# A change to a kernel

A Trainium2 kernel in raw Bass. Each change is traced through the code before it is run; then its result is given, and at the end why.

## The inputs

From the reference program:

~~~python
kernel_name = 'mk_early_fusion_d2_tok_img256_r4_885d6a'
~~~

The reference program's inputs, by name, type and shape:

~~~text
x: float32 [32, 3, 224, 224]
txt: float32 [32, 77, 64]
L0_tok_W: float32 [64, 768]
L0_tok_b: float32 [64]
L0_attn_Lambda_re: float32 [64]
L0_attn_Lambda_im: float32 [64]
L0_attn_P_re: float32 [64]
L0_attn_P_im: float32 [64]
L0_attn_Q_re: float32 [64]
L0_attn_Q_im: float32 [64]
L0_attn_B_re: float32 [64]
L0_attn_B_im: float32 [64]
L0_attn_C_re: float32 [64, 64]
L0_attn_C_im: float32 [64, 64]
L0_attn_step: float32 [1]
L0_attn_D: float32 [1]
L0_attn_W_fc: float32 [64, 64]
L0_attn_b_fc: float32 [64]
L0_attn_ln_g: float32 [64]
L0_attn_ln_b: float32 [64]
L0_ffn_router_w: float32 [8, 64]
L0_ffn_w1: float32 [8, 682, 64]
L0_ffn_w2: float32 [8, 64, 682]
L0_ffn_w3: float32 [8, 682, 64]
L1_attn_w_itr_att: float32 [192]
L1_attn_w1: float32 [128, 64]
L1_attn_w2: float32 [128, 64]
L1_attn_w3: float32 [128, 64]
L1_attn_b1: float32 [64]
L1_attn_b2: float32 [64]
L1_attn_b3: float32 [64]
L1_ffn_Wq_pk: float32 [64, 512]
L1_ffn_pk_keys: float32 [2, 64, 8, 32]
L1_ffn_Wq: float32 [64, 512]
L1_ffn_keys_table: float32 [32768, 64]
L1_ffn_values_table: float32 [32768, 64]
L1_ffn_Wo: float32 [512, 64]
~~~

## The kernel

This version passes the check below. Parts that the changes do not touch are left out, as marked.

~~~python
from contextlib import ExitStack
import concourse.bass as bass
from concourse import mybir
from concourse.alu_op_type import AluOpType as ALU
F32 = mybir.dt.float32
F32R = mybir.dt.float32r
ACT = mybir.ActivationFunctionType
AX = mybir.AxisListType
NB = 32
C = 64
NIMG = 196
TOK = 273
NTXT = TOK - NIMG
CP = 91
# ... lines 15 to 20 stand in the diff
    def __init__(self, nc, stage):
        self.nc, self.stage, self.ctx, self.sems = nc, stage, ExitStack(), []
    def __enter__(self):
        return self
    def __exit__(self, *a):
        done = self.ctx.__exit__(*a)
        self.nc.clear_and_free_semaphores(self.sems)
        self.nc.all_engine_barrier()
        return done
    def sb(self, name, shape, dt=F32):
        return self.ctx.enter_context(self.nc.sbuf_tensor(f"{self.stage}_{name}", shape, dt))
    def ps(self, name, shape, dt=F32):
        return self.ctx.enter_context(self.nc.psum_tensor(f"{self.stage}_{name}", shape, dt))
    def sem(self, name):
        self.sems.append(self.nc.alloc_semaphore(name=f"{self.stage}_{name}"))
        return self.sems[-1]
    def pool_dma_sem(self, name):
        return self.program.enter_context(self.nc.semaphore(f"{self.stage}_{name}"))
    def block(self):
        return self.ctx.enter_context(self.nc.Block())
class Chain:
    def __init__(self, eng, sem, i=0, per=0, done=0):
        self.eng, self.sem, self.i, self.per, self.n = eng, sem, i, per, done
    def step(self, ins):
        self.n += 1
        ins.then_inc(self.sem, 1)
    def sync(self):
        self.eng.wait_ge(self.sem, self.i * self.per + self.n)
    def link(self, ins):
        self.step(ins)
        self.sync()
    def close(self):
# ... lines 53 to 62 stand in the diff
        self.vector_stats(ch, x, j)
        self.vector_var(ch, j)
        self.vector_scale(ch, x, out, j, s)
    def vector_stats(self, ch, x, j):
        for c in range(CH):
            ch.step(self.nc.vector.bn_stats(self.stats[:, j, c, :], x[:, c, :]))
    def vector_var(self, ch, j):
        nc, stats, mv = self.nc, self.stats[:, j], self.mv[:, j]
        ch.sync()
        ch.eng.sem_inc(self.held, 1)
        for c in range(CH):
            ch.step(nc.vector.bn_aggr(mv[:, c, :], stats[:, c, :]))
        ch.sync()
        ch.link(nc.vector.tensor_scalar(mv[:, :, 1], mv[:, :, 1], LN_EPS, None, ALU.add))
        ch.eng.sem_inc(self.var_ready, 1)
    def vector_scale(self, ch, x, out, j, s):
        nc, mv = self.nc, self.mv[:, j]
        ch.eng.wait_ge(self.root_ready, s + 1)
        ch.link(nc.vector.reciprocal(mv[:, :, 1], mv[:, :, 1]))
        for c in range(CH):
            ch.step(nc.vector.tensor_scalar(out[:, c, :], x[:, c, :], mv[:, c, 0:1], mv[:, c, 1:2],
                                            ALU.subtract, ALU.mult))
        ch.sync()
    def scalar(self, act, j, s):
        act.wait_ge(self.var_ready, s + 1)
        sd = self.mv[:, j, :, 1]
# ... lines 89 to 109 stand in the diff
        h_ready = m.sem("h_ready")
# ... lines 111 to 157 stand in the diff
                                                   ident[0:CP, 0:CP])
# ... lines 159 to 209 stand in the diff
    with Mem(nc, "ssm") as m:
        par = m.sb("par", [128, 8])
        cq = m.sb("cq", [128, 2, C + 1])
        tanr = m.sb("tanr", [128, TOK])
        tanc = m.sb("tanc", [CP, CH])
        dft = m.sb("dft", [CP, CH, 2, TOK])
        g2 = m.sb("g2", [128, 6])
        den = m.sb("den", [128, TOK])
        q = m.sb("q", [128, TOK])
        V = m.sb("V", [128, TOK])
        dim = m.sb("dim", [128, TOK])
        R = m.sb("R", [128, 2, 2, C + 1])
        kk = m.sb("kk", [CP, CH, 2, 2, C + 1])
        w = m.sb("w", [CP, CH, 12])
        y = m.sb("y", [CP, CH, 2, C])
        at = m.sb("at", [CP, CH, 2, C])
        kr = m.sb("kr", [C, TOK + CP])
        ps = [m.ps(f"ps{c}", [CP, 512]) for c in range(CH)]
        psk = m.ps("psk", [C, 512])
        loaded, sums, turned, done, stored, dve = (m.sem(n) for n in
                                                   ("loaded", "sums", "turned", "done", "stored", "dve"))
# ... lines 231 to 234 left out
        def _(sp):
            for t, n in ((par, "par"), (cq, "cq"), (tanr, "tanr"), (tanc, "tanc"), (dft, "dft")):
                sp.dma_start(t[:], d[n]).then_inc(loaded, 16)
            sp.wait_ge(done, 1)
            sp.dma_start(d["krev"], kr[:]).then_inc(stored, 16)
            sp.wait_ge(stored, 16)
        @block.vector
        def _(v):
            ch = Chain(v, dve)
            tt, ts, stt = nc.vector.tensor_tensor, nc.vector.tensor_scalar, nc.vector.scalar_tensor_tensor
            v.wait_ge(loaded, 80)
            ch.step(nc.vector.memset(kr[:], 0.0))
            ch.link(ts(g2[:, 0:1], par[:, 6:7], 1e-6, None, ALU.max))
            ch.link(nc.vector.reciprocal(g2[:, 1:2], g2[:, 0:1]))
            ch.link(ts(g2[:, 1:2], g2[:, 1:2], 2.0, None, ALU.mult))
            ch.link(ts(dim[:], tanr[:], g2[:, 1:2], par[:, 1:2], ALU.mult, ALU.subtract))
# ... lines 251 to 253 left out
            ch.link(nc.vector.reciprocal(den[:], den[:]))
# ... lines 255 to 258 left out
            for z in range(2):
# ... lines 260 to 265 left out
                ch.link(tt(R[:, z, 0, :], R[:, z, 0, :], q[:, 0:C + 1], ALU.subtract))
# ... lines 267 to 269 left out
            for c in range(CH):
                ch.link(nc.vector.tensor_copy(kk[:, c].rearrange("p a b c -> p (a b c)"),
                                              ps[c][:, 0:4 * (C + 1)]))
            k10r, k10i = kk[:, :, 0, 0, C], kk[:, :, 0, 1, C]
            k11r, k11i = kk[:, :, 1, 0, C], kk[:, :, 1, 1, C]
            W = [w[:, :, n] for n in range(12)]
            ch.link(ts(W[0], k11r, 1.0, None, ALU.add))
            ch.step(tt(W[1], W[0], W[0], ALU.mult))
            ch.step(tt(W[2], k11i, k11i, ALU.mult))
            ch.sync()
            ch.link(tt(W[1], W[1], W[2], ALU.add))
            ch.step(nc.vector.reciprocal(W[3], W[1]))
            ch.step(tt(W[4], k10r, W[0], ALU.mult))
            ch.step(tt(W[5], k10i, k11i, ALU.mult))
            ch.step(tt(W[6], k10i, W[0], ALU.mult))
            ch.step(tt(W[7], k10r, k11i, ALU.mult))
            ch.sync()
            ch.step(tt(W[4], W[4], W[5], ALU.add))
            ch.step(tt(W[6], W[6], W[7], ALU.subtract))
            ch.sync()
            ch.step(tt(W[8], W[4], W[3], ALU.mult))
            ch.step(tt(W[9], W[6], W[3], ALU.mult))
            ch.sync()
            ch.step(ts(W[10], W[8], -1.0, None, ALU.mult))
            ch.step(ts(W[11], W[9], -1.0, None, ALU.mult))
# ... lines 295 to 313 left out
        def _(pe):
            pe.wait_ge(made, 1)
            for c in range(CH):
                last = nc.tensor.matmul(ps[c][:, 0:4 * (C + 1)], V[:, c * CP:(c + 1) * CP],
# ... lines 318 to 325 left out
def stage_conv(nc, d):
    with Mem(nc, "conv") as m:
# ... lines 328 to 332 left out
        ps = [m.ps(f"ps{j}", [NB, 512]) for j in range(8)]
        x_in = m.sem("x_in")
        toep_in = [m.sem(f"toep_in{g}") for g in range(NG)]
        summed, taken, stored = m.sem("summed"), m.sem("taken"), [m.pool_dma_sem(f"stored{j}") for j in range(2)]
# ... lines 337 to 339 left out
        def _(sp):
            sp.dma_start(x[:], d["xn"].rearrange("b p c e -> p b c e")).then_inc(x_in, 16)
# ... lines 342 to 347 left out
        def _(pe):
            pe.wait_ge(x_in, 16)
            for h in range(C):
                if h % G == 0:
                    pe.wait_ge(toep_in[h // G], 16)
                if h >= 8:
                    pe.wait_ge(taken, h - 7)
                for c in range(CH):
                    last = nc.tensor.matmul(ps[h % 8][:, 0:TOK - c * CP], x[:, :, c, h],
# ... lines 357 to 359 left out
        def _(act):
            for h in range(C):
                g, k = h // G, h % G
                act.wait_ge(summed, h + 1)
                if k == 0 and g >= 2:
                    act.wait_ge(stored[g % 2], g // 2 * 16)
                nc.scalar.activation(y[:, g % 2, k, :], ps[h % 8][:, 0:TOK][:, ::-1], ACT.Copy).then_inc(taken, 1)
        @block.gpsimd
        def _(g_):
            for g in range(NG):
                g_.wait_ge(taken, (g + 1) * G)
                g_.dma_start(d["conv"][:, g * G:(g + 1) * G, :], y[:, g % 2]).then_inc(stored[g % 2], 16)
            for j in range(2):
                g_.wait_ge(stored[j], NG // 2 * 16)
class Tail:
    def __init__(self, nc, m, d, held, ident, names, depth=2):
        self.nc, self.d, self.held, self.ident, self.names, self.depth = nc, d, held, ident, names, depth
        self.h = m.sb("new_h", [CP, depth, CH, C])
        self.x = m.sb("new_x", [CP, depth, CH, C])
        self.xT = m.sb("new_xT", [C, depth, TOK])
        self.ps = m.ps("ps_new_xT", [C, 512])
        self.h_ready = m.sem("new_h_ready")
        self.normed = m.sem("normed")
        self.x_turned = m.sem("x_turned")
# ... lines 384 to 390 stand in the diff
    def vector(self, ch, j, s):
        ch.eng.sem_inc(self.h_ready, 1)
        self.norm.vector(ch, self.h[:, j], self.x[:, j], j, s)
        ch.eng.sem_inc(self.normed, 1)
    def tensor_start(self, pe):
        pe.sem_inc(self.x_turned, self.depth)
    def tensor(self, pe, j, s):
        pe.wait_ge(self.normed, s + 1)
        pe.wait_ge(self.xT_ready, s + 1)
        pe.sem_inc(self.held, 1)
        for c in range(CH):
            last = self.nc.tensor.transpose(self.ps[:, c * CP:(c + 1) * CP], self.x[:, j, c, :],
                                            self.ident[0:CP, 0:CP])
        last.then_inc(self.x_turned, 1)
    def scalar_start(self, act):
        act.sem_inc(self.xT_ready, 1)
    def scalar(self, act, j, s):
        act.wait_ge(self.x_turned, s + (self.depth + 1))
        act.wait_ge(self.out_free, s + 1)
        self.nc.scalar.activation(self.xT[:, j], self.ps[:, 0:TOK], ACT.Copy).then_inc(self.xT_ready, 1)
    def store(self, g, j, s):
        hn, xn, xTn = self.names
        g.wait_ge(self.normed, s + 1)
        g.sem_inc(self.held, 1)
        g.dma_start(self.d[hn][s], self.h[:, j]).then_inc(self.stored[j], 16)
        if xn:
            g.dma_start(self.d[xn][s], self.x[:, j]).then_inc(self.stored[j], 16)
        g.wait_ge(self.xT_ready, s + 2)
        g.sem_inc(self.held, 1)
        g.dma_start(self.d[xTn][s], self.xT[:, j]).then_inc(self.stored[j], 16)
    def free(self, g, j, i):
        kinds = 3 if self.names[1] else 2
# ... lines 423 to 433 stand in the diff
        ident = m.sb("ident", [128, 128])
# ... lines 435 to 467 stand in the diff
                    sp.dma_start(xT[:, j], d["xnT"][s]).then_inc(loaded[j], 16)
# ... lines 469 to 531 stand in the diff
E = 8
HID = 682
HT = 114
NT = 6
GB = 8
def stage_gates(nc, d):
    with Mem(nc, "gates") as m:
        G3 = GB * CH
        ident = m.sb("ident", [128, 128])
        router = m.sb("router", [C, E])
        x = m.sb("x", [C, 2, GB, TOK])
        top = m.sb("top", [CP, G3, 8])
        logit = m.sb("logit", [CP, G3, E])
        ex = m.sb("ex", [CP, G3, E])
        mask = m.sb("mask", [CP, G3, E])
        gate = m.sb("gate", [CP, 2, G3, E])
        s1 = m.sb("s1", [CP, G3])
        gT = m.sb("gT", [E, 2, GB, TOK])
        ps_l = [m.ps(f"ps_l{j}", [CP, 512]) for j in range(2)]
        ps_t = [m.ps(f"ps_t{k}", [E, 512]) for k in range(4)]
        held = m.sem("held")
        consts_in = m.sem("consts_in")
        loaded = [m.sem(f"loaded{j}") for j in range(2)]
        routed, lifted, ex_ready, gate_ready, turned, copied, blocks_turned, dve = (m.sem(n) for n in (
            "routed", "lifted", "ex_ready", "gate_ready", "turned", "copied", "blocks_turned", "dve"))
        stored = [m.pool_dma_sem(f"stored{j}") for j in range(2)]
        out_free = m.sem("out_free")
        block = m.block()
        @block.sync
        def _(sp):
            sp.dma_start(ident[:], d["ident"]).then_inc(consts_in, 16)
            sp.dma_start(router[:], d["routerT"]).then_inc(consts_in, 16)
            with sp.Fori(0, NB // GB // 2) as i:
                for j in range(2):
                    sp.wait_ge(routed, i * 2 + (j + 1))
                    for k in range(GB):
                        sp.dma_start(x[:, j, k], d["x1T"][i * (2 * GB) + (j * GB + k)]).then_inc(loaded[j], 16)
        @block.tensor
        def _(pe):
            pe.sem_inc(routed, 2)
            pe.wait_ge(consts_in, 32)
            def route(b, i, j):
                pe.wait_ge(loaded[j], i * (16 * GB) + 16 * GB)
# ... lines 575 to 582 left out
            with pe.Fori(0, NB // GB // 2) as i:
                for j in range(2):
                    route(i * 2 + j, i, j)
                for j in range(2):
                    b = i * 2 + j
                    pe.wait_ge(gate_ready, b + 1)
                    for k in range(GB):
                        pe.wait_ge(copied, b * GB + (k + 1))
                        pe.sem_inc(held, 1)
                        for c in range(CH):
                            last = nc.tensor.transpose(ps_t[k % 4][:, c * CP:(c + 1) * CP],
                                                       gate[:, j, k * CH + c, :], ident[0:CP, 0:CP])
                        last.then_inc(turned, 1)
        @block.scalar
        def _(act):
            act.sem_inc(copied, 4)
            act.sem_inc(blocks_turned, 2)
            with act.Fori(0, NB // GB // 2) as i:
# ... lines 601 to 603 left out
                for j in range(2):
                    act.wait_ge(out_free, i * 2 + (j + 1))
                    for k in range(GB):
                        act.wait_ge(turned, i * (2 * GB) + (j * GB + k + 1))
                        nc.scalar.activation(gT[:, j, k], ps_t[k % 4][:, 0:TOK], ACT.Copy).then_inc(copied, 1)
                    act.sem_inc(blocks_turned, 1)
        @block.vector
        def _(v):
# ... lines 612 to 614 left out
            with v.Fori(0, NB // GB // 2) as i:
                ch = Chain(v, dve, i, 2 * (1 + G3 + 10))
                for j in range(2):
# ... lines 618 to 624 left out
                    ch.link(tt(logit[:], logit[:], wide(top[:, :, 0]), ALU.subtract))
# ... lines 626 to 629 left out
                    ch.link(nc.vector.reciprocal(s1[:], s1[:]))
# ... lines 631 to 634 left out
                    ch.link(nc.vector.reciprocal(s1[:], s1[:]))
# ... lines 636 to 639 left out
        def _(g):
            g.sem_inc(out_free, 2)
            with g.Fori(0, NB // GB // 2) as i:
                for j in range(2):
                    for k in range(GB):
                        g.wait_ge(copied, i * (2 * GB) + (j * GB + k + 5))
                        g.sem_inc(held, 1)
                        g.dma_start(d["gates"][i * (2 * GB) + (j * GB + k)].rearrange("q h t -> (q h) t"), gT[:, j, k]).then_inc(stored[j], 16)
                for j in range(2):
                    g.wait_ge(stored[j], i * (16 * GB) + 16 * GB)
                    g.sem_inc(out_free, 1)
def stage_experts(nc, d):
    with Mem(nc, "moe") as m:
# ... lines 653 to 655 left out
        ident = m.sb("ident", [128, 128])
# ... lines 657 to 663 left out
        hin = m.sb("hin", [CP, 2, CH, C])
# ... lines 665 to 669 left out
        ps1 = [m.ps(f"ps1{k}", [HT, 512]) for k in range(2)]
        ps3 = [m.ps(f"ps3{k}", [HT, 512]) for k in range(2)]
        psy = [m.ps(f"psy{k}", [128, 512]) for k in range(2)]
        psg = m.ps("psg", [128, 512])
        held = m.sem("held")
# ... lines 675 to 683 left out
        tail = Tail(nc, m, d, held, ident, ("h2", "x2", "x2T"))
# ... lines 685 to 688 left out
        def samples(eng, sample, end):
            sample(0, 0, 0, False)
            sample(0, 1, 1, True)
            with eng.Fori(1, NB // 2) as i:
# ... lines 693 to 696 left out
        def _(sp):
            sp.dma_start(ident[:], d["ident"]).then_inc(weights_in, 16)
# ... lines 699 to 706 left out
            with sp.Fori(0, NB // 2) as i:
                for j in range(2):
                    s = i * 2 + j
                    sp.wait_ge(X_ready, s + 1)
                    for half in range(2):
                        sp.dma_start(x[half * C:half * C + C, j], d["x1T"][s]).then_inc(x_in[j], 16)
                    sp.wait_ge(acc_taken, s + 1)
                    sp.dma_start(hin[:, j], d["h1"][s]).then_inc(rest_in[j], 16)
# ... lines 715 to 719 left out
        def _(pe):
# ... lines 721 to 723 left out
            def up(s, j, n):
                e, t = place(n)
                cols = slice(t * HT, (t + 1) * HT)
                for k, ps, free, off in ((0, ps1, sg_ready, 1), (1, ps3, hh_ready, 3)):
                    pe.wait_ge(free, s * TILES + (n + off))
                    nc.tensor.matmul(ps[n % 2][:, 0:TOK + 1], high[k][:, e, cols], X[:, j], start=True, stop=False)
                    nc.tensor.matmul(ps[n % 2][:, 0:TOK + 1], low[k][:, e, cols], X[:, j], start=False, stop=True)\
# ... lines 731 to 741 left out
            def turn_sums(s, j):
# ... lines 743 to 745 left out
                for c in range(CH):
                    last = nc.tensor.transpose(psg[0:CP, c * 128:(c + 1) * 128],
                                               acc[:, j, c * CP:(c + 1) * CP], ident[:, :])
# ... lines 749 to 768 left out
        def _(act):
# ... lines 770 to 775 left out
            def sample(i, j, s, behind):
                for n in range(TILES):
# ... lines 778 to 780 left out
                    if behind and n == 14:
                        tail.norm.scalar(act, 1 - j, s - 1)
                    if behind and n == 27:
                        tail.scalar(act, 1 - j, s - 1)
            def end(s, j):
                tail.norm.scalar(act, j, s)
# ... lines 787 to 789 left out
        def _(v):
            tt = nc.vector.tensor_tensor
            for e in range(E):
                for k in range(2):
                    v.wait_ge(high_ready, 2 * e + k + 1)
                    tt(low[k][:, e], raw[:, e % RAW, k], high[k][:, e].bitcast(F32), ALU.subtract).then_inc(split, 1)
# ... lines 796 to 800 left out
            def take(s, j, q, part):
                ch = Chain(v, dve_y, s, 2 * Q - 1, done=max(2 * q - 1 + part, 0))
# ... lines 803 to 816 left out
            def add(s, j, half):
                both = psg[0:CP, 0:CH * 128].rearrange("p (c h e) -> p c h e", c=CH, h=2)
                if half == 0:
                    chains["t"] = Chain(v, dve_t, s, 2 + Norm.STEPS)
                    v.wait_ge(acc_turned, s + 1)
                    tail.vector_begin(v, s)
                    chains["t"].step(tt(tail.h[:, j], both[:, :, 0, :], hin[:, j], ALU.add))
                else:
# ... lines 825 to 827 left out
                    v.sem_inc(tail.h_ready, 1)
            def scale(s, j):
                tail.norm.vector_scale(chains["t"], tail.h[:, j], tail.x[:, j], j, s)
                v.sem_inc(tail.normed, 1)
                chains["t"].close()
            def sample(i, j, s, behind):
                v.wait_ge(rest_in[j], i * 48 + 48)
                for n in range(TILES):
# ... lines 836 to 844 left out
                    if behind and n == 10:
                        tail.norm.vector_stats(chains["t"], tail.h[:, 1 - j], 1 - j)
                    if behind and n == 11:
                        tail.norm.vector_var(chains["t"], 1 - j)
# ... lines 849 to 852 left out
            def end(s, j):
# ... lines 854 to 857 left out
                tail.norm.vector_stats(chains["t"], tail.h[:, j], j)
                tail.norm.vector_var(chains["t"], j)
# ... lines 860 to 862 left out
        def _(g):
            nc.gpsimd.memset(X[:].bitcast(F32), 0.0).then_inc(x_high, 1)
            g.sem_inc(tail.out_free, 2)
            g.sem_inc(X_ready, 2)
            g.wait_ge(x_high, 1)
            def sample(i, j, s, behind):
# ... lines 869 to 875 left out
                nc.gpsimd.tensor_tensor(X[C:128, j, 0:TOK], x[C:128, j], X[C:128, j, 0:TOK].bitcast(F32),
                                        ALU.subtract).then_inc(X_ready, 1)
                g.wait_ge(X_ready, s + 3)
                if not first:
                    tail.store(g, j, s - 2)
                    tail.free(g, j, i - 1)
            def end(s, j):
                for j in range(2):
                    tail.store(g, j, NB - 2 + j)
                    tail.free(g, j, NB // 2 - 1)
            samples(g, sample, end)
def stage_pairs(nc, d):
    with Mem(nc, "pair") as m:
        K1 = C + 1
        IN = 4
        ident = m.sb("ident", [128, 128])
# ... lines 892 to 894 left out
        xT = m.sb("xT", [K1, IN, TOK])
        x = m.sb("x", [CP, IN, CH, C])
        hin = m.sb("hin", [CP, IN, CH, C])
# ... lines 898 to 907 left out
        psA = [m.ps(f"psA{c}", [CP, 512]) for c in range(CH)]
        psT = [m.ps(f"psT{c}", [CP, 512]) for c in range(CH)]
        psL = m.ps("psL", [K1, 512])
        held = m.sem("held")
        weights_in = m.sem("weights_in")
        loaded = [m.sem(f"loaded{b}") for b in range(IN)]
        (taken, ones, left_done, left_ready, A_done, max_ready, ex_ready, probs_ready, probs_turned, AT_ready,
         it_done, it_ready, gates_done, gates_ready, mixed) = (m.sem(n) for n in (
             "taken", "ones", "left_done", "left_ready", "A_done", "max_ready", "ex_ready", "probs_ready",
             "probs_turned", "AT_ready", "it_done", "it_ready", "gates_done", "gates_ready", "mixed"))
        dve_f, dve_b, dve_v, dve_t = (m.sem(n) for n in ("dve_f", "dve_b", "dve_v", "dve_t"))
        tail = Tail(nc, m, d, held, ident, ("h3", None, "x3T"), depth=IN)
        block = m.block()
        chunk = lambda c: slice(c * CP, (c + 1) * CP)
        def samples(eng, front, body, end):
# ... lines 923 to 925 left out
            with eng.Fori(0, NB // IN - 1) as i:
# ... lines 927 to 932 left out
        def _(sp):
            for a, n in ((ident, "ident"), (mix, "pair_mix"), (wtop, "pair_top"), (wbot, "pair_bot")):
                sp.dma_start(a[:], d[n]).then_inc(weights_in, 16)
            with sp.Fori(0, NB // IN) as i:
                for b in range(IN):
                    s = i * IN + b
                    sp.wait_ge(taken, s + 1)
                    sp.dma_start(xT[0:C, b], d["x2T"][s]).then_inc(loaded[b], 16)
                    sp.dma_start(x[:, b], d["x2"][s]).then_inc(loaded[b], 16)
                    sp.dma_start(hin[:, b], d["h2"][s]).then_inc(loaded[b], 16)
        @block.tensor
        def _(pe):
# ... lines 945 to 947 left out
            def left(s, b, g):
                pe.wait_ge(loaded[b], g * 48 + 48)
                pe.wait_ge(it_ready, s + 1)
                pe.sem_inc(held, 1)
                nc.tensor.matmul(psL[:, 0:TOK], mix[:], xT[:, b], start=True, stop=True).then_inc(left_done, 1)
            def scores(s, b):
                pe.wait_ge(left_ready, s + 1)
                pe.wait_ge(ex_ready, s + 1)
                for c in range(CH):
                    last = nc.tensor.matmul(psA[c][:, 0:TOK], L[:, chunk(c)], xT[:, b], start=True, stop=True)
# ... lines 958 to 961 left out
            def body(s, b, g, lag):
# ... lines 963 to 968 left out
                for jc in range(CH):
                    for c in range(CH):
                        last = nc.tensor.transpose(psT[jc][:, chunk(c)], ex[:, b % 2, c, chunk(jc)],
                                                   ident[0:CP, 0:CP])
# ... lines 973 to 984 left out
                for c in range(CH):
                    nc.tensor.matmul(psT[c][:, 0:3 * C], xT[:, b, chunk(c)], wtop[:], start=True, stop=False)
# ... lines 987 to 993 left out
        def _(act):
# ... lines 995 to 1010 left out
            def body(s, b, g, lag):
# ... lines 1012 to 1029 left out
                if lag:
                    tail.norm.scalar(act, (b + 1) % 2, s - 1)
                    nc.scalar.activation(spare[:, 0:1], spare[:, 1:2], ACT.Exp)
            def end():
                tail.norm.scalar(act, (NB - 1) % 2, NB - 1)
# ... lines 1035 to 1038 left out
        def _(v):
            tt, ts = nc.vector.tensor_tensor, nc.vector.tensor_scalar
            nc.vector.memset(spare[:], 0.0)
            nc.vector.memset(xT[C:K1], 1.0).then_inc(ones, 1)
            v.sem_inc(taken, IN)
# ... lines 1044 to 1046 left out
            def maxima(s, j):
                chains["f"] = ch = Chain(v, dve_f, s, 3 + 1 + 1 + 3)
# ... lines 1049 to 1054 left out
            def probs(s, j):
                ch = chains["f"]
                v.wait_ge(ex_ready, s + 2)
                ch.link(nc.vector.reciprocal(sm[:, j], sm[:, j]))
# ... lines 1059 to 1063 left out
            def combine(s, b):
                ch = Chain(v, dve_b, s, 5)
                v.wait_ge(gates_ready, s + 2)
                tail.vector_begin(v, s)
# ... lines 1068 to 1071 left out
                ch.link(tt(t1[:], t1[:], hin[:, b], ALU.add))
# ... lines 1073 to 1075 left out
                v.sem_inc(taken, 1)
# ... lines 1077 to 1088 left out
            def begin_norm(s, b):
                ch = Chain(v, dve_v, s, 2 * CH + 1)
                tail.norm.vector_stats(ch, tail.h[:, b], b % 2)
                tail.norm.vector_var(ch, b % 2)
                ch.close()
            def end_norm(s, b):
                ch = Chain(v, dve_t, s, CH + 1)
                tail.norm.vector_scale(ch, tail.h[:, b], tail.x[:, b], b % 2, s)
                ch.close()
                v.sem_inc(tail.normed, 1)
            samples(v, front, body, lambda: end_norm(NB - 1, (NB - 1) % IN))
        @block.gpsimd
        def _(g):
            g.sem_inc(tail.out_free, IN)
            with g.Fori(0, NB // IN) as i:
                for b in range(IN):
                    tail.store(g, b, i * IN + b)
                    tail.free(g, b, i)
HEADS = 8
NK = 64
# ... lines 1109 to 1119 left out
DVE_AT = {"lists": ((3, 7, 8), (9, 10, 11), (12, 13, 14)), "best": (17, 18, 19), "size": 15, "cut": 20,
          "lower": 21, "norm": (25, 26), "low": 27,
          "scale": (4, 5, 6), "max": (15, 16, 16), "max_done": 17, "c_norm": 22, "add": (28, 29, 30)}
def stage_keys(nc, d):
    with Mem(nc, "keys") as m:
        wq = m.sb("wq", [DK, 2, HEADS, C])
        keys = m.sb("keys", [DK, 2, HEADS, NK])
        both = m.sb("both", [C, HEADS, 2, NK])
# ... lines 1128 to 1130 left out
        ps = [m.ps(f"ps{k}", [C, 4, 2, NK]) for k in range(2)]
        pst = [m.ps(f"pst{k}", [128, 4, 128]) for k in range(4)]
        loaded, done, copied, stored, scaled = (m.sem(n) for n in ("loaded", "done", "copied", "stored", "scaled"))
# ... lines 1134 to 1136 left out
        taken = [m.sem(f"taken{k}") for k in range(2)]
        stored_table = [m.pool_dma_sem(f"stored_table{j}") for j in range(2)]
# ... lines 1139 to 1141 left out
        def _(sp):
            sp.dma_start(wq[:], d["wq_pk"]).then_inc(loaded, 16)
            sp.dma_start(keys[:], d["pk_keys"]).then_inc(loaded, 16)
            sp.dma_start(proj[:], d["head_proj"]).then_inc(loaded, 16)
# ... lines 1146 to 1150 left out
            sp.dma_start(d["score_w"].rearrange("h c k -> c h k"),
                         both[:].rearrange("c h p k -> c h (p k)")).then_inc(stored, 16)
            sp.wait_ge(stored, 16)
        @block.tensor
        def _(pe):
            pe.wait_ge(loaded, 48)
            for h in range(HEADS):
                for p in range(2):
                    last = nc.tensor.matmul(ps[h // 4][:, h % 4, p, :], wq[:, p, h, :], keys[:, p, h, :],
# ... lines 1160 to 1163 left out
            for h in range(HEADS):
                pe.wait_ge(raw_in[h % 2], h // 2 * 16 + 16)
                for g in range(QUADS):
                    at = h * QUADS + g
                    if at >= 4:
                        pe.wait_ge(taken[at % 2], at // 2 - 1)
# ... lines 1170 to 1173 left out
        def take(eng, which, copy):
            for h in range(HEADS):
                if h >= 2:
                    eng.wait_ge(new_out[h % 2], h // 2 * 16)
                for g in range(which, QUADS, 2):
                    at = h * QUADS + g
                    eng.wait_ge(projected, at + 1)
                    copy(new[:, h % 2, 4 * g:4 * g + 4], pst[at % 4][:]).then_inc(taken[which], 1)
        @block.scalar
        def _(act):
            for k in range(2):
                act.wait_ge(done, k + 1)
                nc.scalar.activation(both[:, 4 * k:4 * k + 4], ps[k][:], ACT.Copy).then_inc(copied, 1)
            take(act, 0, lambda out, in_: nc.scalar.activation(out, in_, ACT.Copy))
        @block.vector
        def _(v):
            v.wait_ge(loaded, 48)
# ... lines 1191 to 1193 left out
        def _(g_):
            for h in range(HEADS):
                for k in range(2):
                    g_.wait_ge(taken[k], (h + 1) * QUADS // 2)
                g_.dma_start(d["table"][h], new[:, h % 2]).then_inc(stored_table[h % 2], 16)
                g_.wait_ge(stored_table[h % 2], h // 2 * 16 + 16)
                g_.sem_inc(new_out[h % 2], 16)
def stage_memory(nc, d):
    with Mem(nc, "mem") as m:
        ident = m.sb("ident", [128, 128])
# ... lines 1204 to 1212 left out
        S = m.sb("S", [CP, CH, 2 * NK])
# ... lines 1214 to 1239 left out
        held = m.sem("held")
# ... lines 1241 to 1257 left out
        stored = m.sem("stored")
# ... lines 1259 to 1279 left out
        def _(sp):
# ... lines 1281 to 1304 left out
            sp.dma_start(d["out"].rearrange("b (c p) e -> p b c e", p=CP), acc[:]).then_inc(stored, 16)
            sp.wait_ge(stored, 16)
# ... lines 1307 to 1773 left out
~~~

## The check

Each version is built for the chip and then run in the instruction-level simulator with its race detector on. The run must end, and the outputs must be finite and agree with the reference within bounds. A version can fail by a data race, a semaphore race, a deadlock, NaN or inf, wrong values, a read of memory that it has not written, or a refusal by the build. The simulator fills memory that was never written with NaN and refuses most reads of bytes that still belong to an earlier tile.

## Change 1, to the kernel above

~~~diff
--- before.py
+++ after.py
@@ -15,6 +15,7 @@
 CH = 3
 KT = 6
 LN_EPS = 1e-5
+W = 4
 STAGE = 9
 class Mem:
     program = None
@@ -53,10 +54,10 @@
         assert self.n == self.per, (self.n, self.per)
 class Norm:
     STEPS = 11
-    def __init__(self, nc, m, held, name="norm"):
+    def __init__(self, nc, m, held, name="norm", depth=2):
         self.nc, self.held = nc, held
-        self.stats = m.sb(f"{name}_stats", [CP, 2, CH, 6])
-        self.mv = m.sb(f"{name}_mv", [CP, 2, CH, 2])
+        self.stats = m.sb(f"{name}_stats", [CP, depth, CH, 6])
+        self.mv = m.sb(f"{name}_mv", [CP, depth, CH, 2])
         self.var_ready = m.sem(f"{name}_var_ready")
         self.root_ready = m.sem(f"{name}_root_ready")
     def vector(self, ch, x, out, j, s):
@@ -89,21 +90,22 @@
         self.nc.scalar.activation(sd, sd, ACT.Sqrt).then_inc(self.root_ready, 1)
 def stage_tokens(nc, d):
     with Mem(nc, "tok") as m:
-        xp = m.sb("patches", [128, 2, KT, NIMG])
-        hT = m.sb("hT", [C, 2, TOK])
+        xp = m.sb("patches", [128, W, KT, NIMG])
+        hT = m.sb("hT", [C, W, TOK])
         w = m.sb("w", [128, KT, C])
         b = m.sb("b", [C, 1])
         ident = m.sb("ident", [128, 128])
-        h = m.sb("h", [CP, 2, CH, C])
-        xn = m.sb("xn", [CP, 2, CH, C])
-        xT = m.sb("xT", [C, 2, TOK])
-        ps_h = [m.ps(f"ps_h{j}", [C, 512]) for j in range(2)]
-        ps_t = [m.ps(f"ps_t{j}", [CP, CH, C]) for j in range(2)]
-        ps_x = [m.ps(f"ps_x{j}", [C, 512]) for j in range(2)]
+        h = m.sb("h", [CP, W, CH, C])
+        xn = m.sb("xn", [CP, W, CH, C])
+        xT = m.sb("xT", [C, W, TOK])
+        ps = [m.ps(f"ps{j}", [C, 512]) for j in range(W)]
+        ps_h = [p[:, 0:NIMG] for p in ps]
+        ps_t = [m.ps(f"ps_t{j}", [CP, CH, C]) for j in range(W)]
+        ps_x = [p[:, NIMG:NIMG + TOK] for p in ps]
         held = m.sem("held")
         weights_in = m.sem("weights_in")
-        pixels_in = [m.sem(f"pixels_in{j}") for j in range(2)]
-        text_in = [m.sem(f"text_in{j}") for j in range(2)]
+        pixels_in = [m.sem(f"pixels_in{j}") for j in range(W)]
+        text_in = [m.sem(f"text_in{j}") for j in range(W)]
         embedded = m.sem("embedded")
         hT_ready = m.sem("hT_ready")
         h_turned = m.sem("h_turned")
@@ -111,47 +113,47 @@
         normed = m.sem("normed")
         x_turned = m.sem("x_turned")
         xT_ready = m.sem("xT_ready")
-        stored = [m.pool_dma_sem(f"stored{j}") for j in range(2)]
+        stored = [m.pool_dma_sem(f"stored{j}") for j in range(W)]
         out_free = m.sem("out_free")
         dve = m.sem("dve")
-        norm = Norm(nc, m, held)
+        norm = Norm(nc, m, held, depth=W)
         block = m.block()
         @block.sync
         def _(sp):
             sp.dma_start(w[:], d["tokW"]).then_inc(weights_in, 16)
             sp.dma_start(b[:], d["tokb"]).then_inc(weights_in, 16)
             sp.dma_start(ident[:], d["ident"]).then_inc(weights_in, 16)
-            with sp.Fori(0, NB // 2) as i:
-                for j in range(2):
-                    s = i * 2 + j
+            with sp.Fori(0, NB // W) as i:
+                for j in range(W):
+                    s = i * W + j
                     sp.wait_ge(h_turned, s + 1)
                     sp.dma_start(xp[:, j], d["patches"][s]).then_inc(pixels_in[j], 16)
                     sp.dma_start(hT[:, j, NIMG:TOK], d["txtT"][s]).then_inc(text_in[j], 16)
         @block.tensor
         def _(pe):
-            pe.sem_inc(h_turned, 2)
-            pe.sem_inc(x_turned, 2)
+            pe.sem_inc(h_turned, W)
+            pe.sem_inc(x_turned, W)
             pe.wait_ge(weights_in, 48)
-            with pe.Fori(0, NB // 2) as i:
-                for j in range(2):
+            with pe.Fori(0, NB // W) as i:
+                for j in range(W):
                     pe.wait_ge(pixels_in[j], i * 16 + 16)
-                    pe.wait_ge(hT_ready, i * 2 + j + 1)
+                    pe.wait_ge(hT_ready, i * W + (j + 1))
                     for k in range(KT):
                         last = nc.tensor.matmul(ps_h[j][:, 0:NIMG], w[:, k, :], xp[:, j, k, :],
                                                 start=k == 0, stop=k == KT - 1)
                     last.then_inc(embedded, 1)
-                for j in range(2):
-                    pe.wait_ge(hT_ready, i * 2 + j + 3)
+                for j in range(W):
+                    pe.wait_ge(hT_ready, i * W + (j + W + 1))
                     pe.wait_ge(text_in[j], i * 16 + 16)
-                    pe.wait_ge(h_ready, i * 2 + j + 1)
+                    pe.wait_ge(h_ready, i * W + (j + 1))
                     pe.sem_inc(held, 1)
                     for c in range(CH):
                         last = nc.tensor.transpose(ps_t[j][:, c, :], hT[:, j, c * CP:(c + 1) * CP],
                                                    ident[0:C, 0:C])
                     last.then_inc(h_turned, 1)
-                for j in range(2):
-                    pe.wait_ge(normed, i * 2 + j + 1)
-                    pe.wait_ge(xT_ready, i * 2 + j + 1)
+                for j in range(W):
+                    pe.wait_ge(normed, i * W + (j + 1))
+                    pe.wait_ge(xT_ready, i * W + (j + 1))
                     pe.sem_inc(held, 1)
                     for c in range(CH):
                         last = nc.tensor.transpose(ps_x[j][:, c * CP:(c + 1) * CP], xn[:, j, c, :],
@@ -159,51 +161,51 @@
                     last.then_inc(x_turned, 1)
         @block.scalar
         def _(act):
-            act.sem_inc(hT_ready, 2)
-            act.sem_inc(h_ready, 2)
-            act.sem_inc(xT_ready, 2)
+            act.sem_inc(hT_ready, W)
+            act.sem_inc(h_ready, W)
+            act.sem_inc(xT_ready, W)
             act.wait_ge(weights_in, 48)
-            with act.Fori(0, NB // 2) as i:
-                for j in range(2):
-                    act.wait_ge(embedded, i * 2 + j + 1)
-                    act.wait_ge(h_turned, i * 2 + j + 1)
+            with act.Fori(0, NB // W) as i:
+                for j in range(W):
+                    act.wait_ge(embedded, i * W + (j + 1))
+                    act.wait_ge(h_turned, i * W + (j + 1))
                     nc.scalar.activation(hT[:, j, 0:NIMG], ps_h[j][:, 0:NIMG], ACT.Identity,
                                          bias=b[:, 0:1]).then_inc(hT_ready, 1)
-                for j in range(2):
-                    act.wait_ge(h_turned, i * 2 + j + 3)
-                    act.wait_ge(out_free, i * 2 + j + 1)
+                for j in range(W):
+                    act.wait_ge(h_turned, i * W + (j + W + 1))
+                    act.wait_ge(out_free, i * W + (j + 1))
                     nc.scalar.activation(h[:, j], ps_t[j][:], ACT.Copy).then_inc(h_ready, 1)
-                for j in range(2):
-                    norm.scalar(act, j, i * 2 + j)
-                for j in range(2):
-                    act.wait_ge(x_turned, i * 2 + j + 3)
+                for j in range(W):
+                    norm.scalar(act, j, i * W + j)
+                for j in range(W):
+                    act.wait_ge(x_turned, i * W + (j + W + 1))
                     nc.scalar.activation(xT[:, j], ps_x[j][:, 0:TOK], ACT.Copy).then_inc(xT_ready, 1)
         @block.vector
         def _(v):
-            with v.Fori(0, NB // 2) as i:
-                ch = Chain(v, dve, i, 2 * Norm.STEPS)
-                for j in range(2):
-                    v.wait_ge(h_ready, i * 2 + j + 3)
-                    v.wait_ge(out_free, i * 2 + j + 1)
-                    v.wait_ge(x_turned, i * 2 + j + 1)
-                    norm.vector(ch, h[:, j], xn[:, j], j, i * 2 + j)
+            with v.Fori(0, NB // W) as i:
+                ch = Chain(v, dve, i, W * Norm.STEPS)
+                for j in range(W):
+                    v.wait_ge(h_ready, i * W + (j + W + 1))
+                    v.wait_ge(out_free, i * W + (j + 1))
+                    v.wait_ge(x_turned, i * W + (j + 1))
+                    norm.vector(ch, h[:, j], xn[:, j], j, i * W + j)
                     v.sem_inc(normed, 1)
                 ch.close()
         @block.gpsimd
         def _(g):
-            g.sem_inc(out_free, 2)
-            with g.Fori(0, NB // 2) as i:
-                for j in range(2):
-                    s = i * 2 + j
-                    g.wait_ge(h_ready, s + 3)
+            g.sem_inc(out_free, W)
+            with g.Fori(0, NB // W) as i:
+                for j in range(W):
+                    s = i * W + j
+                    g.wait_ge(h_ready, s + W + 1)
                     g.wait_ge(normed, s + 1)
                     g.sem_inc(held, 1)
                     g.dma_start(d["h0"][s], h[:, j]).then_inc(stored[j], 16)
                     g.dma_start(d["xn"][s], xn[:, j]).then_inc(stored[j], 16)
-                    g.wait_ge(xT_ready, s + 3)
+                    g.wait_ge(xT_ready, s + W + 1)
                     g.sem_inc(held, 1)
                     g.dma_start(d["xnT"][s], xT[:, j]).then_inc(stored[j], 16)
-                for j in range(2):
+                for j in range(W):
                     g.wait_ge(stored[j], i * 48 + 48)
                     g.sem_inc(out_free, 1)
 def stage_ssm_kernel(nc, d):
@@ -384,7 +386,7 @@
         self.xT_ready = m.sem("xT_ready")
         self.stored = [m.pool_dma_sem(f"stored{j}") for j in range(depth)]
         self.out_free = m.sem("out_free")
-        self.norm = Norm(nc, m, held)
+        self.norm = Norm(nc, m, held, depth=depth)
     def vector_begin(self, v, s):
         v.wait_ge(self.out_free, s + 1)
         v.wait_ge(self.x_turned, s + 1)
@@ -423,11 +425,11 @@
         g.wait_ge(self.stored[j], i * (16 * kinds) + 16 * kinds)
         g.sem_inc(self.out_free, 1)
     def gpsimd(self, g):
-        g.sem_inc(self.out_free, 2)
-        with g.Fori(0, NB // 2) as i:
-            for j in range(2):
-                self.store(g, j, i * 2 + j)
-            for j in range(2):
+        g.sem_inc(self.out_free, self.depth)
+        with g.Fori(0, NB // self.depth) as i:
+            for j in range(self.depth):
+                self.store(g, j, i * self.depth + j)
+            for j in range(self.depth):
                 self.free(g, j, i)
 def stage_mix(nc, d):
     with Mem(nc, "mix") as m:
@@ -435,33 +437,33 @@
         w = m.sb("w", [C, C])
         D = m.sb("D", [C, 1])
         rows = m.sb("rows", [CP, 3, CH, C])
-        hin = m.sb("hin", [CP, 2, CH, C])
-        xin = m.sb("xin", [CP, 2, CH, C])
-        xT = m.sb("xT", [C, 2, TOK])
-        cv = m.sb("cv", [C, 2, TOK])
-        u = m.sb("u", [C, 2, TOK])
-        y1 = m.sb("y1", [C, 2, TOK])
-        t = m.sb("t", [CP, 2, CH, C])
-        g_ = m.sb("g", [CP, 2, CH, C])
-        y2 = m.sb("y2", [CP, 2, CH, C])
-        ps = [m.ps(f"ps_fc{j}", [CP, CH, C]) for j in range(2)]
+        hin = m.sb("hin", [CP, W, CH, C])
+        xin = m.sb("xin", [CP, W, CH, C])
+        xT = m.sb("xT", [C, W, TOK])
+        cv = m.sb("cv", [C, W, TOK])
+        u = m.sb("u", [C, W, TOK])
+        y1 = m.sb("y1", [C, W, TOK])
+        t = m.sb("t", [CP, W, CH, C])
+        g_ = m.sb("g", [CP, W, CH, C])
+        y2 = m.sb("y2", [CP, W, CH, C])
+        ps = [m.ps(f"ps_fc{j}", [CP, CH, C]) for j in range(W)]
         held = m.sem("held")
         weights_in = m.sem("weights_in")
-        loaded = [m.sem(f"loaded{j}") for j in range(2)]
+        loaded = [m.sem(f"loaded{j}") for j in range(W)]
         taken = m.sem("taken")
         u_ready, y1_ready, fc_done, t_ready, g_ready = (m.sem(n) for n in (
             "u_ready", "y1_ready", "fc_done", "t_ready", "g_ready"))
         dve = m.sem("dve")
-        tail = Tail(nc, m, d, held, ident, ("h1", None, "x1T"))
-        inner = Norm(nc, m, held, "inner")
+        tail = Tail(nc, m, d, held, ident, ("h1", None, "x1T"), depth=W)
+        inner = Norm(nc, m, held, "inner", depth=W)
         block = m.block()
         @block.sync
         def _(sp):
             for a, n in ((ident, "ident"), (w, "fcT"), (D, "skipD"), (rows, "mix_rows")):
                 sp.dma_start(a[:], d[n]).then_inc(weights_in, 16)
-            with sp.Fori(0, NB // 2) as i:
-                for j in range(2):
-                    s = i * 2 + j
+            with sp.Fori(0, NB // W) as i:
+                for j in range(W):
+                    s = i * W + j
                     sp.wait_ge(taken, s + 1)
                     sp.dma_start(hin[:, j], d["h0"][s]).then_inc(loaded[j], 16)
                     sp.dma_start(xin[:, j], d["xn"][s]).then_inc(loaded[j], 16)
@@ -469,63 +471,72 @@
                     sp.dma_start(cv[:, j], d["conv"][s]).then_inc(loaded[j], 16)
         @block.vector
         def _(v):
-            v.sem_inc(taken, 2)
+            v.sem_inc(taken, W)
             v.wait_ge(weights_in, 64)
-            with v.Fori(0, NB // 2) as i:
-                ch = Chain(v, dve, i, 2 * (2 + 1 + 2 * Norm.STEPS + 3))
-                for j in range(2):
+            with v.Fori(0, NB // W) as i:
+                ch = Chain(v, dve, i, W * (2 + 1 + 2 * Norm.STEPS + 3))
+                for j in range(W):
                     v.wait_ge(loaded[j], i * 64 + 64)
-                    v.wait_ge(y1_ready, i * 2 + j + 1)
+                    v.wait_ge(y1_ready, i * W + (j + 1))
                     ch.link(nc.vector.scalar_tensor_tensor(u[:, j], xT[:, j], D[:, 0:1], cv[:, j],
                                                            ALU.mult, ALU.add))
                     v.sem_inc(u_ready, 1)
-                for j in range(2):
-                    v.wait_ge(fc_done, i * 2 + j + 1)
-                    v.wait_ge(g_ready, i * 2 + j + 1)
+                for j in range(W):
+                    v.wait_ge(fc_done, i * W + (j + 1))
+                    v.wait_ge(g_ready, i * W + (j + 1))
                     ch.link(nc.vector.tensor_tensor(t[:, j], ps[j][:], rows[:, 0], ALU.add))
                     v.sem_inc(t_ready, 1)
-                for j in range(2):
-                    v.wait_ge(g_ready, i * 2 + j + 3)
+                for j in range(W):
+                    v.wait_ge(g_ready, i * W + (j + W + 1))
                     ch.link(nc.vector.tensor_tensor(y2[:, j], g_[:, j], xin[:, j], ALU.add))
-                    inner.vector(ch, y2[:, j], y2[:, j], j, i * 2 + j)
-                    tail.vector_begin(v, i * 2 + j)
+                    inner.vector_stats(ch, y2[:, j], j)
+                    inner.vector_var(ch, j)
+                for j in range(W):
+                    inner.vector_scale(ch, y2[:, j], y2[:, j], j, i * W + j)
+                    tail.vector_begin(v, i * W + j)
                     ch.link(nc.vector.tensor_tensor(y2[:, j], y2[:, j], rows[:, 1], ALU.mult))
                     ch.link(nc.vector.tensor_tensor(y2[:, j], y2[:, j], rows[:, 2], ALU.add))
                     ch.link(nc.vector.tensor_tensor(tail.h[:, j], y2[:, j], hin[:, j], ALU.add))
                     v.sem_inc(taken, 1)
-                    tail.vector(ch, j, i * 2 + j)
+                    v.sem_inc(tail.h_ready, 1)
+                    tail.norm.vector_stats(ch, tail.h[:, j], j)
+                    tail.norm.vector_var(ch, j)
+                for j in range(W):
+                    tail.norm.vector_scale(ch, tail.h[:, j], tail.x[:, j], j, i * W + j)
+                    v.sem_inc(tail.normed, 1)
                 ch.close()
         @block.scalar
         def _(act):
-            act.sem_inc(y1_ready, 2)
-            act.sem_inc(g_ready, 2)
+            act.sem_inc(y1_ready, W)
+            act.sem_inc(g_ready, W)
             tail.scalar_start(act)
-            with act.Fori(0, NB // 2) as i:
-                for j in range(2):
-                    act.wait_ge(u_ready, i * 2 + j + 1)
+            with act.Fori(0, NB // W) as i:
+                for j in range(W):
+                    act.wait_ge(u_ready, i * W + (j + 1))
                     nc.scalar.activation(y1[:, j], u[:, j], ACT.Gelu).then_inc(y1_ready, 1)
-                for j in range(2):
-                    act.wait_ge(t_ready, i * 2 + j + 1)
+                for j in range(W):
+                    act.wait_ge(t_ready, i * W + (j + 1))
                     nc.scalar.activation(g_[:, j], t[:, j], ACT.Gelu).then_inc(g_ready, 1)
-                for j in range(2):
-                    inner.scalar(act, j, i * 2 + j)
-                    tail.norm.scalar(act, j, i * 2 + j)
-                for j in range(2):
-                    tail.scalar(act, j, i * 2 + j)
+                for j in range(W):
+                    inner.scalar(act, j, i * W + j)
+                for j in range(W):
+                    tail.norm.scalar(act, j, i * W + j)
+                for j in range(W):
+                    tail.scalar(act, j, i * W + j)
         @block.tensor
         def _(pe):
             tail.tensor_start(pe)
             pe.wait_ge(weights_in, 64)
-            with pe.Fori(0, NB // 2) as i:
-                for j in range(2):
-                    pe.wait_ge(y1_ready, i * 2 + j + 3)
+            with pe.Fori(0, NB // W) as i:
+                for j in range(W):
+                    pe.wait_ge(y1_ready, i * W + (j + W + 1))
                     pe.sem_inc(held, 1)
                     for c in range(CH):
                         last = nc.tensor.matmul(ps[j][:, c, :], y1[:, j, c * CP:(c + 1) * CP], w[:],
                                                 start=True, stop=True)
                     last.then_inc(fc_done, 1)
-                for j in range(2):
-                    tail.tensor(pe, j, i * 2 + j)
+                for j in range(W):
+                    tail.tensor(pe, j, i * W + j)
         @block.gpsimd
         def _(g):
             tail.gpsimd(g)
~~~

### Trace

1. Hunks in order.
- Module: adds `W = 4`.
- `Norm`: `stats` and `mv` take `depth` slots.
- `stage_tokens` buffers: `xp, hT, h, xn, xT` get 4 slots. `ps_h[j]` becomes columns 0:196 and `ps_x[j]` columns 196:469 of one `ps{j}`. `ps_t` has 4 tensors. `pixels_in`, `text_in` and `stored` have 4 each.
- `stage_tokens` engines: loops are `NB // W` = 8 trips of 4, and initial credits are 4.
- `Tail`: its norm takes `depth`, and its `gpsimd` loops over `depth`.
- `stage_mix`: 4 slots and 4 `ps_fc`. The vector order is split into stats/var for all j, then scale, then the tail.

2. Does `W` collide? In `stage_ssm_kernel`, `W = [w[:, :, n] ...]` is assigned inside the vector closure, so it is local there. The token and mix bodies assign no `W`, so they read 4.

3. Space. `xp` is 4\*6\*196\*4 = 18816 bytes per partition and `hT` is 4368, so the growth is small. Token PSUM is 4 `ps` plus 4 `ps_t`, which is 8 banks at one bank each. Was `ps_t` (768 bytes) already bank-padded? If packed, the old `ps_x0` would start at byte 1536 of a bank and its 1092 bytes would cross into the next. The passing layout therefore points to padding, and 8 banks fit exactly. Mix uses 4 + 1.

4. Operands in the shared bank. 196 + 273 = 469 columns, at most 512. `ps_x[j]` starts at byte 784, a multiple of 4, and ends at byte 1876, so every output stays in one bank. The start flag of the `ps_h` group clears only written bits over the bank, and the finished `ps_x` data stay. The six-matmul group of `ps_h[j]` has no `ps_x[j]` transpose between its members, because TensorE issues one loop after the other. Accumulation is intact.

5. Token credits, first trip. `hT_ready` starts at 4. The embedding for j=0 waits for 1, and the h transpose waits for 0+0+4+1 = 5, the real activation of sample 0. `h_ready` on VectorE waits for 5, and `x_turned` on ScalarE waits for 5. Middle trip i=3, j=2: `h_ready` waits for 12+7 = 19 = 4 + 15 samples, the real sample 14. Last trip i=7, j=3: 28+8 = 36 = 4+32. The counts fit.

6. Token slots. The pixel DMA waits `h_turned` s+1, so slot j is free after sample s-4. `h` and `xn` are rewritten after `out_free` s+1, which follows `stored[j]` at i\*48+48, three DMAs of 16. `ps_t[j]` is rewritten after `h_ready` i\*W+j+1. The chain closes at 4\*11 = 44. These buffers are covered.

7. Does the shared `ps{j}` bank have an order within a trip? ScalarE reads `ps_h[j]` and increments `hT_ready`. TensorE waits for i\*W+j+5 before the h transpose, and only later writes `ps_x[j]`. That direction is ordered.

8. Across trips: what orders the ScalarE read of `ps_x[0]` in trip 0 before the TensorE write of `ps_h[0]` in trip 1? The reader is `nc.scalar.activation(xT[:, j], ps_x[j][:, 0:TOK], ACT.Copy).then_inc(xT_ready, 1)`. The writer's waits are `pixels_in[0]` at 32 and `hT_ready` at 1\*4+1 = 5.
- `pixels_in[0]` at 32 comes from a DMA issued after `h_turned` reaches 5, the h transpose of sample 0. That precedes its normalization.
- `hT_ready` at 5 is the first ScalarE activation of trip 0, before any xT copy.
- Earlier TensorE waits in trip 0 include `xT_ready` at 1 to 4, all met by the initial 4, and `normed` at 1 to 4.

9. Could `normed` carry the order? `normed` 4 needs ScalarE's square root of sample 3. ScalarE issues that before the first xT copy, so it proves nothing about the copies. The copy of sample 3 is further unordered: it waits for `x_turned` 8, while TensorE goes straight from that transpose to the embeddings of trip 1. For j=3 the writer waits only for `hT_ready` 8 and `pixels_in[3]` 32, both independent of `xT_ready` 8.

10. Does this matter when the bytes are disjoint (0:196 against 196:469)? The PSUM page of the Trainium skill states that TensorE writing and ScalarE reading one bank and quadrant at once is a collision, disjoint columns included. Both operands cover partitions 0:64, hence quadrants 0 and 1. Before the change `ps_h` and `ps_x` were separate 512-column tensors, so the missing edge touched no common bank. The old waits are kept but the memory is now shared.

11. How close in time? The copy of sample 0 probably ends while VectorE scales sample 3. Each embedding has six matmuls, so `ps_h[3]` comes well after the fourth copy starts. Actual overlap may be rare, and a detector of simultaneous access might see none. One that checks ordering per bank sees an unordered pair in each of the 7 trip crossings.

12. Mix counts. Per sample: u 1, t 1, y2 1, inner 11, rows and residual 3, tail 11, which makes 28. The constant is 2+1+22+3 = 28, times 4. `loaded[j]` is four DMAs, 64 per trip. They match.

13. Mix deadlock? VectorE raises all four inner `var_ready` first. ScalarE roots all four, and VectorE's `vector_scale` waits for s+1. The tail variances then come one per sample, and ScalarE's second loop takes them in order. TensorE's `tail.tensor` waits for `xT_ready` s+1, one credit plus the earlier copies, and ScalarE's last loop supplies these. No cycle.

14. Mix slots. `y1[j]` is rewritten after `u_ready`, raised by VectorE after last trip's `fc_done` wait. `ps_fc[j]` is rewritten after `y1_ready` i\*W+j+5, which follows the same chain past the t add. `tail.h` and `tail.x` follow `vector_begin`. The `mv` slots are per j and each norm has its own. `tail.xT` waits for `out_free`. All are covered.

15. Other `Tail` users. The pairs stage has depth 4 and uses norm slots `b % 2`, inside the larger buffer. The experts stage keeps depth 2. Nothing changes there.

16. Weighing. Counts, space and liveness hold. The one open place is bank `ps{j}` in the token stage: TensorE's next-trip `ps_h[j]` write against ScalarE's `ps_x[j]` copy, with no wait on `xT_ready` between them. The forecast is a reported race on that bank. The doubt is whether the detector works per bank or only on shared bytes or simultaneous access. If it does not work per bank, the values come out right.

Verdict before the run: it fails with a data race (chance of passing: 36 in 100).

### Result

The version failed with a data race.

~~~text
PsumBankConflict: PSUM bank conflict (core 0): PE WRITE(tok_ps0) and the earlier Activation READ(tok_ps0) both use PSUM bank 0, partitions 0-31, and nothing orders them: the earlier instruction is Activation instruction #13 and engine PE is only synchronized with Activation instructions through #12.
Prior Instruction I-296 : ACT Activation wait:S[tok_x_turned]>=R[Activation_tmp_267] out=[dt.float32@tok_xT_set:[[1092, 64], [1, 273]]] in=[dt.float32@tok_ps0_set+196:[[512, 64], [1, 273]], 0, 1, 0] func=ActivationFunctionType.Copy  update:S[tok_xT_ready]++1
Current Instruction I-136 :  PE Matmult wait:S[tok_hT_ready]>=R[PE_tmp_133] out=[dt.float32@tok_ps0_set:[[512, 64], [1, 196]]] in=[dt.float32@tok_patches_set:[[4704, 128], [1, 196]], dt.float32@tok_w_set:[[384, 128], [1, 64]]] start_tensor_calc=True stop_tensor_calc=False tile_size=(128, 64) tile_position=(0, 0) 
~~~

## Trying a fix

Step 8 found this fault. The message's earlier instruction, Activation #13, is the `ps_x[0]` copy that raises `tok_xT_ready`. The PE Matmult is the first `ps_h[0]` matmul of a later trip, waiting on `tok_hT_ready`; PE is synchronized only through Activation #12. Both use `tok_ps0`, PSUM bank 0.

~~~diff
--- before.py
+++ after.py
@@ -138,4 +138,5 @@
                 for j in range(W):
                     pe.wait_ge(pixels_in[j], i * 16 + 16)
+                    pe.wait_ge(xT_ready, i * W + (j + 1))
                     pe.wait_ge(hT_ready, i * W + (j + 1))
                     for k in range(KT):
~~~

`xT_ready` starts at `W` = 4, so the copy of sample s-4 brings it to s+1, exactly the new count. Each `ps_h[j]` group then follows the previous `ps_x[j]` copy. The first trip passes on credits, and later trips wait only for copies whose transposes TensorE already issued, so no cycle arises. No space or increment changes. The remaining risk is a fault in the mix stage that this stop hid; its counts and slots hold on a recount. Chance of passing: 90 in 100.

The patched version passed the check.

The pass confirms that the added `xT_ready` wait orders the bank and that the mix stage hid no second fault from the check; the patched version was not run on a chip. The patch cures the fault. It gives up the overlap of the next trip's `ps_h[j]` group with the `ps_x[j]` copy, and keeps four slots and the packed banks. It leaves the wait at i\*W+(j+1) before the x transposes already met. No other place needs mending.

## Why change 1 failed

The deciding rule is the one on the PSUM page of the Trainium skill: a TensorE write and a ScalarE read at one time in one bank and 32-partition quadrant collide on the chip, disjoint columns included. The code permitted that; actual overlap is a matter of timing. Before the change, `ps_h{j}` and `ps_x{j}` were separate 512-column tensors in separate banks, so the same waits were harmless.

The trace in hindsight. Steps 8 to 10 decided it: the writer's waits do not cover the xT copy, `normed` does not carry the order either, and the bank is shared. They hold. Recounted: 196 + 273 = 469 columns, bytes 784 to 1876, 18816 and 4368 bytes, 28 mix steps per sample, 7 trip crossings.

Step 11's timings ("probably ends while VectorE scales sample 3", and `ps_h[3]` coming "well after the fourth copy starts") were guesses, and were not measured. Its doubt about the detector is settled: it needs neither shared bytes nor simultaneous access, only a missing order within a bank and partition group. Step 3's bank padding was inferred from the old layout. Steps 12 to 14, on the mix stage, agree with the pass of the patched version.

To carry over. When two PSUM tensors are packed into one bank to make room for more slots, list every pair of different engines whose accesses to either part share a 32-partition quadrant, and find a wait for each direction, including the next loop trip, even if the columns are disjoint. Accesses in different quadrants of the bank do not collide.
